# A change to a kernel

A Trainium2 kernel in raw Bass. Each change is traced through the code before it is run; then its result is given, and at the end why.

## The inputs

The reference program's inputs, by name, type and shape:

~~~text
x: float32 [3125, 64]
src: int32 [100000]
dst: int32 [100000]
edge_attr_64: float32 [100000, 64]
edge_type_8: int32 [100000]
edge_weight: float32 [100000]
L0_gnn_W0: float32 [64, 64]
L0_gnn_b0: float32 [64]
L0_gnn_a0: float32 [1, 128]
L0_gnn_ab0: float32 [1]
L0_gnn_W1: float32 [64, 64]
L0_gnn_b1: float32 [64]
L0_gnn_a1: float32 [1, 128]
L0_gnn_ab1: float32 [1]
L0_gnn_W2: float32 [64, 64]
L0_gnn_b2: float32 [64]
L0_gnn_a2: float32 [1, 128]
L0_gnn_ab2: float32 [1]
L1_gnn_u: float32 [16, 64]
L1_gnn_W1a: float32 [128, 128]
L1_gnn_b1a: float32 [128]
L1_gnn_W1b: float32 [128, 64]
L1_gnn_b1b: float32 [64]
L1_gnn_W2a: float32 [192, 128]
L1_gnn_b2a: float32 [128]
L1_gnn_W2b: float32 [128, 64]
L1_gnn_b2b: float32 [64]
L2_gnn_weight: float32 [8, 64, 64]
L2_gnn_self_loop_w: float32 [64, 64]
L3_gnn_W1p: float32 [128, 64]
L3_gnn_b1p: float32 [128]
L3_gnn_W1n: float32 [128, 64]
L3_gnn_b1n: float32 [128]
L3_gnn_W2p: float32 [64, 128]
L3_gnn_b2p: float32 [64]
L3_gnn_W2n: float32 [64, 128]
L3_gnn_b2n: float32 [64]
~~~

## The kernel

This version passes the check below. Parts that the changes do not touch are left out, as marked.

~~~python
import concourse.bass as bass
from concourse import mybir
from contextlib import ExitStack, contextmanager
FP32 = mybir.dt.float32
FP16 = mybir.dt.float16
BF16 = mybir.dt.bfloat16
UINT8 = mybir.dt.uint8
INT32 = mybir.dt.int32
INT16 = mybir.dt.int16
ALU = mybir.AluOpType
ACT = mybir.ActivationFunctionType
AX = mybir.AxisListType
P = 128
N = 3125
E = 100000
D = 64
H = 128
RELS = 8
TN = 125
NT = N // TN
NPAD = NT * P
ET = 784
EPAD = ET * P
NB = 5
NSTEP = NT // NB
BATCH = 4
PRE_JOBS = 8
ET_LOADED = NT * PRE_JOBS * BATCH
CAP = 192
SLOTS = 3
# ... lines 31 to 35 left out
FIELD = H + 3
REC = H + 6
META = REC - H
RING = 3
MARK_SLOTS = 14
FILL = 5
DIRECT = 5
STAGED = PRE_JOBS - DIRECT
PER_LAYER = 36
WIN = 25
NWIN = N // WIN
GROUP_WIN = 5
GROUP = GROUP_WIN * WIN
NGROUP = N // GROUP
COLS = NT * WIN
# ... lines 51 to 69 left out
def weight_sources(d):
    row = lambda a: a.partition_broadcast(P)
    column = lambda a: a.rearrange("(n o) -> n o", o=1)
    at = {}
    for l in range(3):
        at[f"W0{l}"] = d[f"L0_gnn_W{l}"]
        at[f"b_0{l}"] = row(d[f"L0_gnn_b{l}"])
        at[f"a_src{l}"] = row(d[f"L0_gnn_a{l}"][0, :])
        at[f"a_dst{l}"] = row(d[f"L0_gnn_a{l}"][1, :])
        at[f"b_att{l}"] = row(d[f"L0_gnn_ab{l}"])
    at.update({
# ... lines 81 to 88 left out
    return at
# ... lines 90 to 92 left out
    def sem(name):
        held.append(nc.alloc_semaphore(f"{tag}_{name}"))
        return held[-1]
# ... lines 96 to 100 left out
        self.eng, self.sem, self.n = eng, sem, 0
# ... lines 102 to 108 left out
class Program:
    def __init__(self, nc, ctx, dram):
        self.nc, self.ctx, self.dram = nc, ctx, dram
        sb = self.sb
# ... lines 113 to 116 left out
        self.ident16 = sb("ident16", [P, P], FP16)
# ... lines 118 to 125 left out
        self.zero_rec = sb("zero_rec", [P, REC])
# ... lines 127 to 133 left out
        self.table = sb("table", [P, NT, H])
# ... lines 135 to 138 left out
        self.big = sb("big", [P, NT, H])
        self.s_turned = sb("s_turned", [NT, 2, P])
        self.weight = {}
        for name, rows, cols in WEIGHTS:
            self.weight[name] = sb("w_" + name, [rows, cols])
        self.psum = ctx.enter_context(nc.psum_tensor("psum", [P, 8, 512], FP32))
        dram_rows = lambda name, rows, cols: nc.dram_tensor(name, (rows, cols), FP32, kind="Internal").ap()
        self.slots = dram_rows("slots", NSLOT, REC)
        self.recs = nc.dram_tensor("recs", (P, NT * STAGED * BATCH, REC), FP32, kind="Internal").ap()
# ... lines 148 to 152 left out
    def place_slots(self):
        sb = self.sb
        self.slot_lo = sb("slot_lo", [P, NTILE], FP16)
        self.slot_key = sb("slot_key", [P, NTILE], FP16)
# ... lines 157 to 159 left out
    def sb(self, name, shape, dtype=FP32):
        return self.ctx.enter_context(self.nc.sbuf_tensor(name, shape, dtype))
    def psum_cols(self, first_bank, parts, cols):
        flat = self.psum[:, :, :].rearrange("p b c -> p (b c)")
        return flat[0:parts, 512 * first_bank:512 * first_bank + cols]
# ... lines 165 to 168 left out
def setup(k):
    nc, d = k.nc, k.dram
    with ExitStack() as ctx, semaphores(nc, "su") as sem:
        sb = lambda name, shape, dt=FP32: ctx.enter_context(nc.sbuf_tensor(name, shape, dt))
# ... lines 173 to 176 left out
        with nc.Block() as block:
# ... lines 178 to 197 left out
            def _(dve):
                v = nc.vector
                v.memset(k.big[:, :, :], 0.0).then_inc(cleared, 1)
# ... lines 201 to 209 left out
def edge_slots(k, meta):
    nc, d = k.nc, k.dram
    with ExitStack() as ctx, semaphores(nc, "es") as sem:
        sb = lambda name, shape, dt=FP32: ctx.enter_context(nc.sbuf_tensor("es_" + name, shape, dt))
# ... lines 214 to 225 left out
        total, before = sb("total", [P, 1]), sb("before", [P, 2])
        lane_f, tiles_f = sb("lane_f", [P, 1]), sb("tiles_f", [P, 1])
        ps_row, ps_prev = k.psum[0:1, 0, 0:P], k.psum[:, 1, 0:1]
        ps_first, ps_carry = k.psum[:, 2, 0:P], k.psum[:, 3, 0:NT]
        ps_before, ps_all = k.psum[:, 4, 0:1], k.psum[:, 5, 0:1]
        with nc.Block() as block:
# ... lines 232 to 238 left out
            def _(act):
                act.wait_ge(loaded, 4 * 16)
                per = SLOTS * FILL * REC
                flat = k.big[:, :, :].rearrange("p t c -> p (t c)")
# ... lines 243 to 361 left out
class Attention:
    def __init__(self, k):
        nc = k.nc
        self.counts = nc.dram_tensor("edge_counts", (NPAD, NPAD), FP32, kind="Internal").ap()
# ... lines 366 to 371 left out
def edge_keys(k, att, key_s, key_t, base_s, ramp, win_bounds):
    nc, d = k.nc, k.dram
    with ExitStack() as ctx, semaphores(nc, "ek") as sem:
        sb = lambda name, shape, dt=FP32: ctx.enter_context(nc.sbuf_tensor("ek_" + name, shape, dt))
# ... lines 376 to 389 left out
        with nc.Block() as block:
            @block.gpsimd
            def _(pool):
                g = nc.gpsimd
                g.iota(tile_no_i[:, :], pattern=[[1, ET]], base=0, channel_multiplier=0)
                g.iota(first_t_i[:, :], pattern=[[0, 1]], base=0, channel_multiplier=WIN)
# ... lines 396 to 415 left out
            def _(dve):
# ... lines 417 to 422 left out
                chain.link(v.tensor_scalar(first_t[:, 1:2], first_t[:, 0:1], WIN - 1.0, None, ALU.add))
# ... lines 424 to 433 left out
                chain.link(v.scalar_tensor_tensor(key_s[:, 0:ET], hi[:, :], float(WIN), dst[:, :], ALU.mult, ALU.add))
                magic_round(v, chain, window[:, :], dst[:, :], 1.0 / WIN, -0.48)
                chain.link(v.scalar_tensor_tensor(key_s[:, 0:ET], window[:, :], float(COLS - WIN), key_s[:, 0:ET],
# ... lines 437 to 451 left out
                chain.link(v.tensor_scalar(row[:, 2, :], row[:, 1, :], -1.0, None, ALU.add))
                chain.link(v.scalar_tensor_tensor(row[:, 2, :], row[:, 0, :], float(PACK), row[:, 2, :], ALU.mult, ALU.add))
                chain.link(v.tensor_copy(win_bounds[:, :], row[:, 2, :]))
def build_counts(k, att, meta):
    nc = k.nc
    PS_SETS = 3
    with ExitStack() as ctx:
        sb = lambda name, shape, dt=FP32: ctx.enter_context(nc.sbuf_tensor("bc_" + name, shape, dt))
        key_s, key_t = sb("key_s", [P, ET + PAD_TILES]), sb("key_t", [P, ET + PAD_TILES])
        base_s = sb("base_s", [P, NWIN])
        ramp, win_bounds = sb("ramp", [P, COLS], FP16), sb("win_bounds", [1, NWIN], INT32)
        edge_keys(k, att, key_s, key_t, base_s, ramp, win_bounds)
        sem = ctx.enter_context(semaphores(nc, "bc"))
        first_ready, first_used = sem("first_ready"), sem("first_used")
# ... lines 466 to 479 stand in the diff
        side_done, side_taken = sem("side_done"), sem("side_taken")
        scattered = [sem(f"scattered{j}") for j in range(DIRECT)]
        zero_out = sem("zero_out")
        MARK_CHUNKS = [(0, 4)] + [(x, x + 3) for x in range(4, NT, 3)]
        NMARK = len(MARK_CHUNKS)
# ... lines 485 to 491 stand in the diff
        def side_job(g, x):
            if g == 0:
                return x, 6 + x % 2
            at = SIDE_ORDER.index(x)
            return g * SIDES + at + PRE_JOBS - SIDES, 6 + at % 2
        def last_marks(i):
            return NGROUP * SIDES + i + PRE_JOBS - SIDES, 6 + i % 2
        def window_range(eng, at):
            word = eng.value_load(win_bounds[0:1, at:at + 1], min_val=PACK * 0 + 1, max_val=PACK * ET + ET // BUILD)
            bound = "edge_keys bounds it"
            first = nc.s_assert_within(word >> 8, 0, ET, skip_runtime_bounds_check_because=bound)
            return first, nc.s_assert_within(word & (PACK - 1), 1, ET // BUILD, skip_runtime_bounds_check_because=bound)
        def block_count(eng):
# ... lines 505 to 507 left out
        with nc.Block() as block:
            @block.vector
            def _(dve):
                v = nc.vector
                def one_hots(j, first, to_s, to_t, ready):
                    column = lambda a, at: a[:, bass.ds(at, 1)]
                    for u in range(BUILD):
                        t = nc.s_assert_within(first + u, 0, ET + PAD_TILES - 1,
                                               skip_runtime_bounds_check_because="no range ends behind the padding")
                        v.tensor_scalar(to_t[:, u, :], ramp[:, 0:P], column(key_t, t), None, ALU.is_equal)
                        last = v.tensor_scalar(to_s[:, u, :], ramp[:, :], column(key_s, t), column(base_s, j),
                                               ALU.subtract, ALU.is_equal)
                    last.then_inc(ready, 1)
# ... lines 521 to 523 left out
                for at in range(NWIN):
                    first, steps = window_range(dve, at)
                    if at:
                        dve.wait_ge(first_used, at)
                    one_hots(at, first, first_s, first_t, first_ready)
                    before = blocks()
                    with dve.Fori(0, steps) as i:
                        dve.wait_ge(more_used, before + i)
                        dve.sem_inc(fence, 1)
                        one_hots(at, first + (i + 1) * BUILD, more_s, more_t, more_ready)
                    nc.regs_add(done, done, steps)
            @block.tensor
            def _(pe):
                def products(y, from_s, from_t, start, used):
                    for u in range(BUILD):
                        for a, b in ((0, 512), (512, COLS)):
                            last = nc.tensor.matmul(ps[y][:, a:b], from_t[:, u, :], from_s[:, u, a:b],
                                                    start=start and u == 0, stop=True, skip_group_check=True)
                    last.then_inc(used, 1)
                def edge_products(g, j, mark_sum):
                    job, bank = side_job(g, j)
                    pe.wait_ge(attr_in[j], g * 16 + 16)
# ... lines 546 to 552 stand in the diff
                            last.then_inc(summed, 1)
                    last.then_inc(side_done, 1)
                def turn_marks(g, i, job, bank, mark_sum=False):
                    a, b = MARK_CHUNKS[i]
                    pe.wait_ge(above_ready, g + 1)
                    pe.wait_ge(side_taken, job - 1)
                    for t in range(a, b):
                        last = nc.tensor.matmul(k.psum[0:GROUP, bank, (t - a) * P:(t - a + 1) * P], above[:, t, :],
                                                ident[:, :], start=t == a, stop=True, skip_group_check=True)
                        if mark_sum and t == a:
                            last.then_inc(summed, 1)
                    last.then_inc(side_done, 1)
                pe.wait_ge(ident_ready, 1)
                done, blocks = block_count(pe)
# ... lines 567 to 575 stand in the diff
                    with pe.Fori(0, steps) as i:
                        pe.wait_ge(more_ready, before + i)
                        pe.sem_inc(fence, 1)
                        products(y, more_s, more_t, False, more_used)
                    nc.regs_add(done, done, steps)
                    if not sides(g, w):
                        pe.wait_ge(more_used, before + steps)
                        pe.sem_inc(summed, 1)
                    for n, x in enumerate(sides(g, w)):
                        if x < PRE_JOBS:
                            edge_products(g, x, n == 0)
                        else:
                            turn_marks(g - 1, x - PRE_JOBS, *side_job(g, x), n == 0)
                for i in range(NMARK):
                    turn_marks(NGROUP - 1, i, *last_marks(i))
            @block.scalar
# ... lines 592 to 602 stand in the diff
                    if g and j < DIRECT:
                        act.wait_ge(scattered[j], g * (16 * BATCH))
                    if g and j >= DIRECT:
                        act.wait_ge(rec_out[j - DIRECT], g * 16)
                    act.wait_ge(side_done, job + 1)
                    nc.scalar.activation(rec[:, j, :, 0:H], k.psum[:, bank, :].rearrange("p (t c) -> p t c", c=P),
                                         ACT.Copy).then_inc(side_taken, 1)
                    first = (g * PRE_JOBS + j) * BATCH
                    nc.scalar.activation(rec[:, j, :, H:REC], meta[:, first:first + BATCH, :], ACT.Copy)\
                        .then_inc(rec_made, 1)
                def take_marks(g, i, job, bank):
                    a, b = MARK_CHUNKS[i]
                    if i == 0 and g:
                        act.wait_ge(marks_out, g * 16)
                    act.wait_ge(side_done, job + 1)
                    nc.scalar.activation(marks[:, a * P:b * P], k.psum[0:GROUP, bank, 0:(b - a) * P], ACT.Copy)\
# ... lines 619 to 638 stand in the diff
            @block.gpsimd
            def _(pool):
                pool.wait_ge(k.filled, 16 * (NCHUNK // FILL))
                pool.indirect_dma_start(k.slots, bass.IndirectOffsetOnAxis(k.zero_idx[:, 0:1], 0),
                                        k.zero_rec[:, :], None).then_inc(zero_out, 16)
                for g in range(NGROUP):
                    for j in range(DIRECT):
                        first = (g * PRE_JOBS + j) * BATCH
                        if first < ET:
                            pool.wait_ge(rec_made, g * PRE_JOBS + j + 1)
                            for t in range(BATCH):
                                pool.indirect_dma_start(k.slots,
                                                        bass.IndirectOffsetOnAxis(k.idx[:, first + t:first + t + 1], 0),
                                                        rec[:, j, t, :], None).then_inc(scattered[j], 16)
                pool.wait_ge(zero_out, 16)
                for j in range(DIRECT):
                    pool.wait_ge(scattered[j], 16 * BATCH * len(range(j, ET // BATCH, PRE_JOBS)))
            @block.sync
            def _(sp):
# ... lines 658 to 664 stand in the diff
                        first = (g * STAGED + j - DIRECT) * BATCH
                        sp.dma_start(k.recs[:, first:first + BATCH, :], rec[:, j, :, :]).then_inc(rec_out[j - DIRECT], 16)
                def store_marks(g):
                    sp.wait_ge(side_taken, (g + 1) * SIDES + PRE_JOBS if g < NGROUP - 1 else ALL_JOBS)
# ... lines 669 to 675 stand in the diff
                    for j in range(PRE_JOBS):
                        store_rec(g, j)
                        if g + 1 < NGROUP:
# ... lines 679 to 687 stand in the diff
def attention_layer(k, layer, att):
    nc = k.nc
    tag, last_layer = f"a{layer}", layer == 2
    PER_BANK = 7
    spread_first = PER_LAYER - NT
    spread_on = layer < 2
    first_batch = layer * PER_LAYER
    def staged_tile(i):
        i += first_batch
        return (i // STAGED * PRE_JOBS + DIRECT + i % STAGED) * BATCH
    def marks_loaded(g):
        return 16 * (layer * len(range(g % MARK_SLOTS, NGROUP, MARK_SLOTS)) + g // MARK_SLOTS + 1)
    with ExitStack() as ctx, semaphores(nc, tag) as sem:
        sb = lambda name, shape, dt=FP32: ctx.enter_context(nc.sbuf_tensor(f"{tag}_{name}", shape, dt))
        s_all = k.table[:, :, :].rearrange("p t c -> p (t c)")
        shift_2 = k.big[:, :, :].rearrange("p t c -> p (t c)")
        shift_1 = sb("shift_1", [P, NPAD])
        marks, marks_in = att.marks_now, att.marks_in
        s_max, d_group, e_top, e_max = (sb(n, [GROUP, NGROUP]) for n in ("s_max", "d_group", "e_top", "e_max"))
        shifts, shifts_t = sb("shifts", [P, 2 * NGROUP]), sb("shifts_t", [2 * NGROUP, P])
        s_low, s_rest = sb("s_low", [P, NT]), sb("s_rest", [P, NT])
        counts, probs = sb("counts", [P, N]), sb("probs", [P, N])
# ... lines 710 to 719 left out
        moved = sb("moved", [P, RING, BATCH, REC])
# ... lines 721 to 725 left out
        with nc.Block() as block:
            @block.sync
            def _(sp):
                def load_moved(i):
                    if i >= RING:
                        sp.wait_ge(scattered[i % RING], i // RING * (16 * BATCH))
                    first = (i + first_batch) * BATCH
                    sp.dma_start(moved[:, i % RING, :, :], k.recs[:, first:first + BATCH, :]).then_inc(moved_in[i % RING], 16)
                def load_counts(s, c):
                    sp.dma_start(counts[:, chunk[c]], att.counts[s * P:(s + 1) * P, chunk[c]]).then_inc(counts_in[c], 16)
                def load_marks(g):
                    sp.dma_start(marks[:, g % MARK_SLOTS, :], att.marks[g * GROUP:(g + 1) * GROUP, :])\
# ... lines 738 to 742 left out
                with nc.allow_non_contiguous_dma(reason="a few thousand scores"):
                    sp.dma_start(d_group[:, :], att.score_rows[1, :].rearrange("(g p) -> p g", p=P)[0:GROUP, :])\
# ... lines 745 to 747 left out
                for g in range(NGROUP - MARK_SLOTS):
# ... lines 749 to 753 left out
                sp.dma_start(att.shift_rows.rearrange("a (g p) -> (a g) p", p=GROUP), shifts_t[:, 0:GROUP])\
# ... lines 755 to 771 left out
            def _(dve):
# ... lines 773 to 783 left out
                for g in range(NGROUP):
# ... lines 785 to 787 left out
                    products = (shift_1[0:GROUP, :], shift_2[0:GROUP, :])[g % 2]
                    v.tensor_tensor_reduce(out=products, in0=marks[:, g % MARK_SLOTS, :], in1=s_all[0:GROUP, :],
                                           scale=1.0, scalar=0.0, op0=ALU.mult, op1=ALU.max,
                                           accum_out=s_max[:, g:g + 1]).then_inc(marks_used, 1)
                dve.wait_ge(marks_used, NGROUP)
# ... lines 793 to 795 left out
                v.tensor_tensor(shifts[0:GROUP, 0:NGROUP], d_group[:, :], e_max[:, :], ALU.subtract)
                v.scalar_tensor_tensor(shifts[0:GROUP, NGROUP:2 * NGROUP], d_group[:, :], SLOPE, e_max[:, :],
                                       ALU.mult, ALU.subtract).then_inc(shift_step, 1)
                dve.wait_ge(shift_step, 2)
                v.tensor_copy(shifts_t[:, :], k.psum[0:2 * NGROUP, 7, 0:P]).then_inc(shift_step, 1)
                def top(s, c):
                    cols = chunk[c]
                    dve.wait_ge(raised, s * NQ + c + 1)
                    v.scalar_tensor_tensor(tops[:, cols], shift_1[:, cols], s_rest[:, s:s + 1], shift_2[:, cols],
                                           ALU.add, ALU.max).then_inc(topped, 1)
                def mask(s, c):
                    cols = chunk[c]
# ... lines 808 to 810 left out
                    v.scalar_tensor_tensor(probs[:, cols], exps[:, cols], 1.0, counts[:, cols], ALU.min, ALU.mult)\
                        .then_inc(masked, 1)
                def tile(s, first=False):
                    for c in range(NQ):
                        if first:
                            dve.wait_ge(shifts_in[c], 32)
                        top(s, c)
                        if c >= 2 or not first:
# ... lines 819 to 828 left out
                for b in range(0, NT, PER_BANK):
                    dve.wait_ge(turned, b // PER_BANK + 1)
                    n = min(PER_BANK, NT - b)
                    v.tensor_copy(k.acc[0:TN, b:b + n, 0:D + 1],
                                  k.psum[0:TN, b // PER_BANK, 0:n * (D + 1)].rearrange("p (t c) -> p t c", c=D + 1))
            @block.scalar
            def _(act):
                def exponentials(s, c):
                    act.wait_ge(topped, s * NQ + c + 1)
                    act.wait_ge(masked, s * NQ + c + 1)
                    cols = chunk[c]
                    nc.scalar.activation(exps[:, cols], tops[:, cols], ACT.Exp, bias=s_low[:, s:s + 1])\
# ... lines 841 to 846 left out
            def _(pool):
                for i in range(PER_LAYER if spread_on else 0):
                    pool.wait_ge(moved_in[i % RING], i // RING * 16 + 16)
                    for t in range(BATCH):
                        at = staged_tile(i) + t
                        pool.indirect_dma_start(k.slots, bass.IndirectOffsetOnAxis(k.idx[:, at:at + 1], 0),
                                                moved[:, i % RING, t, :], None).then_inc(scattered[i % RING], 16)
                if spread_on:
                    for y in range(RING):
                        pool.wait_ge(scattered[y], 16 * BATCH * len(range(y, PER_LAYER, RING)))
            @block.tensor
            def _(pe):
                pe.wait_ge(shift_step, 1)
                nc.tensor.transpose(k.psum[0:2 * NGROUP, 7, 0:P], shifts[:, :], k.ident[:, :]).then_inc(shift_step, 1)
                def add_up(s, c):
                    pe.wait_ge(masked, s * NQ + c + 1 + NQ)
                    for a in range(CUTS[c], CUTS[c + 1], BANK):
                        b = min(a + BANK, N)
                        last = nc.tensor.matmul(sums[:, a:b], k.z[:, s, 0:D + 1], probs[:, a:b], start=s == 0, stop=True,
                                                skip_group_check=True)
                    last.then_inc(used, 1)
# ... lines 868 to 873 left out
                for t in range(NT):
                    at = (t % PER_BANK) * (D + 1)
                    to, tile = k.psum[0:TN, t // PER_BANK, at:at + D + 1], sums_t[:, t * TN:(t + 1) * TN]
                    if last_layer:
                        last = nc.tensor.transpose(to, tile, k.ident[0:D + 1, 0:D + 1])
                    else:
                        last = nc.tensor.matmul(to, tile, w_next[:, :], start=True, stop=True)
                    if t % PER_BANK == PER_BANK - 1 or t == NT - 1:
                        last.then_inc(turned, 1)
# ... lines 883 to 889 left out
def edge_pass(k, tag, kind, pieces, table, width, cols):
    nc = k.nc
    LOADS, READ_AHEAD = 5, 3
    SPELL_AHEAD, LOOK_AHEAD = 6, 3
    ROW_SLOTS, DST_SLOTS, MSG_SLOTS, SUM_SLOTS = 8, 4, 4, 3
    edges, relations = kind == "edges", kind == "relations"
    HOT_SLOTS = 2 if relations else 8
# ... lines 897 to 904 left out
    with ExitStack() as ctx, semaphores(nc, tag) as sem:
        sb = lambda name, shape, dt=FP32: ctx.enter_context(nc.sbuf_tensor(f"{tag}_{name}", shape, dt))
        described, spelled, hot_made, looked_up = sem("described"), sem("spelled"), sem("hot_made"), sem("looked_up")
        key_taken, rows_taken, msg_made, dst_made = sem("key_taken"), sem("rows_taken"), sem("msg_made"), sem("dst_made")
        added, evacuated, step = sem("added"), sem("evacuated"), sem("step")
# ... lines 910 to 917 left out
        if edges:
            rec = sb("rec", [P, LOADS, FILL * SLOTS, REC])
            sums = sb("sums", [P, SUM_SLOTS, SLOTS, FIELD])
            square = sb("square", [P, 2, SLOTS * P])
        if relations:
            rows = sb("rows", [P, ROW_SLOTS, SLOTS, width])
            key_rows = sb("key_rows", [P, 2, SLOTS * P], FP16)
# ... lines 925 to 927 left out
        else:
            hot_src = sb("hot_src", [P, HOT_SLOTS, SLOTS * P], BF16)
            msg = sb("msg", [P, MSG_SLOTS, SLOTS, cols])
        if kind == "near":
            factor = sb("factor", [P, MSG_SLOTS, SLOTS, 2])
        left_rec, left_f = sb("left_rec", [P, REC]), sb("left_f", [P, 1])
        left_no = sb("left_no", [P, 1], INT32)
        left_row, left_out = sb("left_row", [P, width]), sb("left_out", [P, FIELD])
        left_dst = k.big
        wide = 3 * D if relations else cols
        def key_bank(n):
            return k.psum[:, n % KEY_BANKS, 0:SLOTS * P]
        def row_bank(n):
            if relations:
                return k.psum[:, 2 + 2 * (n % 2):4 + 2 * (n % 2), :]
            return k.psum[:, KEY_BANKS + n % ROW_BANKS, 0:SLOTS * found].rearrange("p (s c) -> p s c", c=found)
        def targets(c):
            first = k.slot_dst[:, c * SLOTS:(c + 1) * SLOTS]
            return bass.AP(first.tensor, first.offset, [[NTILE, P], [1, 2], [1, 2], [0, P]])
        def sum_bank(j):
            return k.psum[:, 6 + j % 2, 0:2 * wide].rearrange("p (w c) -> p w c", c=wide)
        with nc.Block() as block:
            @block.sync
            def _(sp):
# ... lines 952 to 957 left out
                if edges:
                    for b in range(NCHUNK // FILL):
                        if b >= LOADS:
                            sp.wait_ge(rows_taken, (b - LOADS + 1) * FILL)
                        first = b * FILL * SLOTS * P
                        source = k.slots[first:first + FILL * SLOTS * P, :]
                        sp.dma_start(rec[:, b % LOADS, :, :].rearrange("p (c s) f -> p c (s f)", s=SLOTS),
# ... lines 965 to 982 left out
            def _(pool):
                for n, c in enumerate(FETCHES):
                    if n >= ROW_SLOTS:
                        pool.wait_ge(added, FETCHES[n - ROW_SLOTS] + 1)
                    for s in range(SLOTS):
                        at = c * SLOTS + s
                        pool.indirect_dma_start(rows[:, n % ROW_SLOTS, s, 0:width], None, table,
                                                bass.IndirectOffsetOnAxis(k.slot_rel[:, at:at + 1], 0))\
                            .then_inc(rows_in[n % ROW_SLOTS], 16)
                left_count = pool.value_load(k.left_tiles[0:1, 0:1], min_val=1, max_val=EPAD // P)
                with pool.Fori(0, left_count) as i:
                    pool.wait_ge(left_idx, i + 1)
                    pool.sem_inc(fence, 1)
                    pool.indirect_dma_start(left_row[:, :], None, table,
                                            bass.IndirectOffsetOnAxis(left_no[:, 0:1], 0)).then_inc(left_rows, 16)
            @block.vector
            def _(dve):
                v, chain = nc.vector, Chain(dve, step)
                def describe(b):
                    got = rec[:, b % LOADS, :, :]
                    at = slice(b * FILL * SLOTS, (b + 1) * FILL * SLOTS)
                    i, pair = b * FILL % NT, b * FILL // NT
                    dve.wait_ge(rec_in[b % LOADS], 16 * (b // LOADS + 1))
                    first = k.tile_first[:, i:i + FILL, :].rearrange("p t s -> p (t s)")
                    v.tensor_scalar(k.slot_dst[:, at], got[:, :, H + 4], -float(2 * P * pair), None, ALU.add)
                    v.tensor_copy(k.slot_w[:, at, :], got[:, :, H + 1:H + 3])
                    v.scalar_tensor_tensor(k.slot_rel[:, at], got[:, :, H + 3], float(RELS), got[:, :, H + 5],
                                           ALU.mult, ALU.add)
                    chain.link(v.tensor_tensor(k.slot_lo[:, at], got[:, :, H + 3], first, ALU.subtract))
                    v.scalar_tensor_tensor(k.slot_key[:, at], got[:, :, H + 5], float(P), k.slot_lo[:, at],
                                           ALU.mult, ALU.add).then_inc(described, 1)
                def hot_source(c):
# ... lines 1015 to 1018 left out
                    for rel in range(RELS):
                        last = v.tensor_scalar(hot_src[:, n % HOT_SLOTS, rel, :], key_rows[:, n % 2, :],
                                               k.lane[:, rel:rel + 1], None, ALU.is_equal)
                    last.then_inc(hot_made, 1)
# ... lines 1023 to 1038 left out
                def message(c):
                    got = looked(c)
                    if edges:
# ... lines 1042 to 1044 left out
                        v.tensor_tensor(sums[:, c % SUM_SLOTS, :, :], got, rec[:, c // FILL % LOADS, part:part + SLOTS, 0:FIELD],
# ... lines 1046 to 1078 left out
                dve.wait_ge(evacuated, NPAIR)
                left_count = dve.value_load(k.left_tiles[0:1, 0:1], min_val=1, max_val=EPAD // P)
                with dve.Fori(0, left_count) as i:
# ... lines 1082 to 1118 left out
                    for b in range(0, NT, 4):
                        n = min(4, NT - b)
                        bank = k.psum[:, b // 4, :].rearrange("p (t c) -> p t c", c=P)
                        last = v.tensor_tensor(to[:, b:b + n, 0:main], to[:, b:b + n, 0:main], bank[:, 0:n, 0:main], ALU.add)
                    if edges:
                        last = v.tensor_tensor(k.acc[:, :, H:FIELD], k.acc[:, :, H:FIELD],
                                               k.psum[:, 7, 0:NT * 3].rearrange("p (t c) -> p t c", c=3), ALU.add)
                    last.then_inc(left_free, 1)
                dve.wait_ge(left_free, 2)
                if relations:
                    chain.link(v.tensor_tensor(k.table[:, :, 0:D], k.table[:, :, 0:D], k.table[:, :, D:2 * D], ALU.add))
                    v.tensor_tensor(k.acc[:, :, 0:D], k.acc[:, :, 0:D], k.table[:, :, 0:D], ALU.add)
            @block.scalar
            def _(act):
                def take_key(c):
# ... lines 1134 to 1137 left out
                    nc.scalar.activation(key_rows[:, n % 2, :], key_bank(n), ACT.Copy).then_inc(key_taken, 1)
                def take_rows(c):
# ... lines 1140 to 1144 left out
                    nc.scalar.activation(msg[:, n % MSG_SLOTS, 0:2, :], got[:, 0, 0:6 * D].rearrange("p (s c) -> p s c", s=2),
                                         ACT.Copy)
                    nc.scalar.activation(msg[:, n % MSG_SLOTS, 2, :], got[:, 1, 0:3 * D], ACT.Copy).then_inc(msg_made, 1)
# ... lines 1148 to 1168 left out
                def evacuate(j):
                    act.wait_ge(added, (j + 1) * NT)
                    n = min(2, NT - 2 * j)
                    if relations:
                        nc.scalar.activation(k.table[:, 2 * j:2 * j + n, :], sum_bank(j)[:, 0:n, D:3 * D], ACT.Copy)
                    main = D if relations else wide
                    nc.scalar.activation(k.acc[:, 2 * j:2 * j + n, 0:main], sum_bank(j)[:, 0:n, 0:main], ACT.Copy)\
                        .then_inc(evacuated, 1)
                nc.scalar.preload_act_table(ACT.Copy)
# ... lines 1178 to 1193 left out
            def _(pe):
                def spell(c):
# ... lines 1196 to 1201 left out
                    for s in range(SLOTS):
                        at = c * SLOTS + s
                        last = nc.tensor.matmul(key_bank(n)[:, s * P:(s + 1) * P], key[:, at:at + 1].broadcast_to([P, P]),
                                                k.ident16[:, :], start=s == 0, stop=True, skip_group_check=True)
                    last.then_inc(spelled, 1)
                def look_up(c):
# ... lines 1208 to 1213 left out
                    if relations:
                        if n >= 2:
                            pe.wait_ge(msg_made, n - 1)
                        for s in range(SLOTS):
                            to = got[:, s // 2, s % 2 * 3 * D:(s % 2 + 1) * 3 * D]
                            for r in range(RELS):
                                last = nc.tensor.matmul(to, hot_src[:, n % HOT_SLOTS, r, s * P:(s + 1) * P], pieces[:, row, r, :],
                                                        start=s != 1 and r == 0, stop=True, skip_group_check=True)
                    else:
                        if n >= ROW_BANKS:
                            pe.wait_ge(rows_taken, LOOKUPS[n - ROW_BANKS] + 1)
                        for s in range(SLOTS):
                            for piece in range(3):
                                last = nc.tensor.matmul(got[:, s, :], hot_src[:, n % HOT_SLOTS, s * P:(s + 1) * P],
                                                        pieces[:, row, piece, :], start=s == 0 and piece == 0, stop=True,
                                                        skip_group_check=True)
                    last.then_inc(looked_up, 1)
                def add_up(c):
# ... lines 1232 to 1240 left out
                    if i == 0 and j >= 2:
                        pe.wait_ge(evacuated, j - 1)
                    for w in range(min(2, NT - 2 * j)):
                        for s in range(2):
                            if not relations:
                                hot, got, width_now = hot_dst, msg[:, c % MSG_SLOTS, w + s, :], cols
# ... lines 1247 to 1250 left out
                            last = nc.tensor.matmul(sum_bank(j)[:, w, 0:width_now], hot[:, c % DST_SLOTS, w, s, :], got,
                                                    start=i == 0 and w == 0 and s == 0, stop=True,
                                                    skip_group_check=True)
                    last.then_inc(added, 1)
# ... lines 1255 to 1261 left out
                pe.wait_ge(evacuated, NPAIR)
                left_count = pe.value_load(k.left_tiles[0:1, 0:1], min_val=1, max_val=EPAD // P)
                with pe.Fori(0, left_count) as i:
# ... lines 1265 to 1269 left out
                    for t in range(NT):
                        last = nc.tensor.matmul(k.psum[:, t // 4, t % 4 * P:t % 4 * P + main], left_dst[:, t, :],
                                                left_out[:, 0:main], start=t % 4 == 0, stop=True, skip_group_check=True)
                    if edges:
                        for t in range(NT):
                            last = nc.tensor.matmul(k.psum[:, 7, t * 3:t * 3 + 3], left_dst[:, t, :], left_out[:, H:FIELD],
                                                    start=t == 0, stop=True, skip_group_check=True)
                    last.then_inc(left_sum, 1)
class NodePhase:
    def __init__(self, k, tag):
        self.k, self.tag = k, tag
        self.before = self.load = self.store = self.after = None
        self.w_mid = self.w_out = self.mid_bias = None
        self.kdim = self.cols = 0
# ... lines 1284 to 1288 left out
    def build(self):
        k, nc, tag = self.k, self.k.nc, self.tag
        with semaphores(nc, tag) as sem:
# ... lines 1292 to 1301 left out
            width = P if self.cols <= P else 512
            ps_out = k.psum_cols(3 if width > P else 4, P, NB * width).rearrange("p (t c) -> p t c", c=width)
            with nc.Block() as block:
                @block.vector
                def _(dve):
# ... lines 1307 to 1309 left out
                    if self.load:
                        def store_step(i):
# ... lines 1312 to 1314 left out
                            self.store(i, ps_out[:, :, 0:self.cols]).then_inc(stored, 1)
# ... lines 1316 to 1329 left out
                def _(pe):
                    if self.global_bias:
                        nc.tensor.matmul(k.psum[:, 7, 0:1], k.weight["W2a_u"][:, :], k.weight["c_u"][:, :],
                                         start=True, stop=True).then_inc(self.fold_out, 1)
                    if self.load:
                        with pe.Fori(0, NSTEP) as i:
                            pe.wait_ge(staged, i + 1)
                            pe.sem_inc(fence, 1)
                            for j in range(NB):
                                last = nc.tensor.transpose(ps_t[:, j * P:(j + 1) * P],
                                                           k.node_in[:, j, 0:self.kdim], k.ident[:, :])
                            last.then_inc(turned, 1)
# ... lines 1342 to 1344 left out
                            if self.w_mid is not None:
                                for a, b in ((0, 512), (512, NB * P)):
                                    last = nc.tensor.matmul(ps_mid[:, a:b], self.w_mid, k.node_inT[0:self.kdim, a:b],
                                                            start=True, stop=True)
                                last.then_inc(mid_sum, 1)
# ... lines 1350 to 1354 left out
                            for j in range(NB):
                                last = nc.tensor.matmul(ps_out[:, j, 0:self.cols], turned_in[0:rows, j * P:(j + 1) * P],
                                                        self.w_out, start=True, stop=True)
                            last.then_inc(out_sum, 1)
                    if self.least:
                        pe.wait_ge(self.fold_in, 1)
                        nc.tensor.transpose(k.psum[0:1, 7, 0:P], k.per_node[:, 0, 0:1], k.ident[:, :])\
                            .then_inc(self.fold_out, 1)
                        pe.wait_ge(self.fold_in, 2)
                        nc.tensor.matmul(k.psum[:, 7, 256:257], k.ones[0:1, :], k.per_node[0:1, 0, 1:2],
# ... lines 1365 to 1370 left out
                def _(act):
# ... lines 1372 to 1376 left out
                    if self.load:
                        with act.Fori(0, NSTEP) as i:
                            act.wait_ge(turned, i + 1)
                            nc.scalar.activation(k.node_inT[0:self.kdim, :], ps_t[:, :], ACT.Copy).then_inc(copied, 1)
# ... lines 1381 to 1424 left out
def attention_nodes(k, layer, att):
# ... lines 1426 to 1429 left out
        phase.kdim, phase.cols, phase.w_out = D, D, w[f"W0{layer}"][:, :]
# ... lines 1431 to 1437 left out
        phase.before = before
    def after(dve, chain):
# ... lines 1440 to 1448 left out
        v.tensor_reduce(k.per_node[0:1, 0, 1:2], k.psum[0:1, 7, 0:P], AX.X, ALU.min).then_inc(phase.fold_in, 1)
# ... lines 1450 to 1457 left out
    phase.after = after
# ... lines 1459 to 1470 left out
    phase.kdim, phase.cols, phase.w_out = D, H, k.weight["W1a_node"][:, :]
# ... lines 1472 to 1479 left out
    phase.before, phase.after = before, after
# ... lines 1481 to 1487 left out
    phase.kdim, phase.cols, phase.w_out = H, D, k.weight["W1b"][:, :]
# ... lines 1489 to 1506 left out
    phase.before, phase.store = before, store
# ... lines 1508 to 1512 left out
    phase.kdim, phase.cols = 2 * D, D
# ... lines 1514 to 1522 left out
    phase.before, phase.after = before, after
# ... lines 1524 to 1527 left out
def relation_table(k, pieces):
    phase, v = NodePhase(k, "rt"), k.nc.vector
    wide = k.big[:, 0:RELS * D * NB // H, :].rearrange("p t c -> p (t c)").rearrange("p (t c) -> p t c", c=RELS * D)
    phase.kdim, phase.cols, phase.w_out = D, RELS * D, k.weight["Wrel"][:, :]
    phase.load = lambda i: v.tensor_copy(k.node_in[:, :, 0:D], k.x[:, bass.ds(i * NB, NB), :])
    def store(i, ps):
        by_relation = lambda a: a.rearrange("p t (r f) -> p t r f", r=RELS)
        value, rest = by_relation(wide[:, 0:NB:2, :]), by_relation(k.rel_rest[:, :, :])
        to = pieces[:, bass.ds(i * LOOKED_UP, LOOKED_UP), :, :]
        part = lambda j: to[:, :, :, j * D:(j + 1) * D]
        v.tensor_copy(wide[:, :, :], ps).then_inc(phase.inner, 1)
# ... lines 1539 to 1551 left out
    phase.kdim, phase.cols, phase.w_out = D, D, k.weight["Wself"][:, :]
# ... lines 1553 to 1565 left out
    phase.after = after
# ... lines 1567 to 1576 left out
    phase.kdim, phase.cols = 2 * D, 2 * D
# ... lines 1578 to 1588 left out
    phase.before, phase.after = before, after
# ... lines 1590 to 1604 left out
    phase.after = after
# ... lines 1606 to 1622 left out
INTS = ("src", "dst", "dst_rows", "src_rank", "dst_rank", "type_rank")
def program(nc, dram, out):
    with ExitStack() as ctx:
# ... lines 1626 to 1633 left out
        with nc.sbuf_tensor("marks_now", [GROUP, MARK_SLOTS, NPAD], UINT8) as att.marks_now, semaphores(nc, "am") as sem:
# ... lines 1635 to 1640 left out
        with nc.sbuf_tensor("edge_pieces", [P, NT, 3, FIELD], BF16) as pieces:
# ... lines 1642 to 1645 left out
        with nc.sbuf_tensor("rel_pieces", [P, looked_up, RELS, 3 * D], BF16) as pieces:
# ... lines 1647 to 1649 left out
        with nc.sbuf_tensor("near_pieces", [P, NT, 3, D + 2], BF16) as pieces:
# ... lines 1651 to 1653 left out
        with nc.sbuf_tensor("far_pieces", [P, NT, 3, H], BF16) as pieces:
# ... lines 1655 to 1657 left out
def layout(inputs):
# ... lines 1659 to 1677 left out
    attr = np.zeros((EPAD, D), a["edge_attr_64"].dtype)
# ... lines 1679 to 1692 left out
def kernel(**inputs):
# ... lines 1694 to 1697 left out
    dram = {name: nc.dram_tensor("in_" + name, tuple(shape), INT32 if name in INTS else FP32, kind="ExternalInput").ap()
# ... lines 1699 to 1701 left out
    return run(nc, [arrays], core_ids=[0]).results[0]["out"].reshape(NT, P, D)[:, :TN].reshape(N, D)
~~~

## The check

Each version is built for the chip and then run in the instruction-level simulator with its race detector on. The run must end, and the outputs must be finite and agree with the reference within bounds. A version can fail by a data race, a semaphore race, a deadlock, NaN or inf, wrong values, a read of memory that it has not written, or a refusal by the build. The simulator fills memory that was never written with NaN and refuses most reads of bytes that still belong to an earlier tile.

## Change 1, to the kernel above

~~~diff
--- before.py
+++ after.py
@@ -466,14 +466,16 @@
         more_ready, more_used = sem("more_ready"), sem("more_used")
         summed, evacuated, above_ready, fence = sem("summed"), sem("evacuated"), sem("above_ready"), sem("fence")
         ident_ready = sem("ident_ready")
-        counts_out, marks_out = sem("counts_out"), sem("marks_out")
+        counts_out, marks_out = [sem("counts_out0"), sem("counts_out1")], sem("marks_out")
         first_s, first_t = sb("first_s", [P, BUILD, COLS], FP16), sb("first_t", [P, BUILD, P], FP16)
         more_s, more_t = sb("more_s", [P, BUILD, COLS], FP16), sb("more_t", [P, BUILD, P], FP16)
-        counts, above = sb("counts", [P, NT, GROUP]), sb("above", [P, NT, GROUP], FP16)
+        counts, above = sb("counts", [P, 2, NT, 2 * GROUP]), sb("above", [P, NT, GROUP], FP16)
         ident = sb("ident", [P, P], FP16)
         marks = sb("marks", [GROUP, NPAD], UINT8)
         ps = [k.psum_cols(2 * y, P, COLS) for y in range(PS_SETS)]
-        rec, attr = sb("rec", [P, PRE_JOBS, BATCH, REC]), sb("attr", [D, PRE_JOBS, BATCH * P])
+        rec = sb("rec", [P, PRE_JOBS, BATCH, REC])
+        attr_rows = lambda j, a: a[0:D, :, :].rearrange("p t c -> p (t c)")[:, j * BATCH * P:(j + 1) * BATCH * P]
+        attr = [attr_rows(j, k.big) if j < 6 else attr_rows(j - 6, k.h) for j in range(PRE_JOBS)]
         rec_made = sem("rec_made")
         attr_in = [sem(f"attr_in{j}") for j in range(PRE_JOBS)]
         rec_out = [sem(f"rec_out{j}") for j in range(STAGED)]
@@ -485,7 +487,9 @@
         SIDE_AFTER = ((0, 1, 2), (3, 4, 5), (8, 9, 6), (10, 11, 12, 7), (13, 14, 15))
         SIDE_ORDER = [x for after in SIDE_AFTER for x in after]
         SIDES = len(SIDE_ORDER)
-        BACK = (2, 2, 5, 3, 3)
+        def count_cols(g):
+            first = g % 2 * GROUP
+            return counts[:, g // 2 % 2, :, first:first + GROUP]
         ALL_JOBS = NGROUP * SIDES + PRE_JOBS - SIDES + NMARK
         def sides(g, w):
             return [x for x in SIDE_AFTER[w] if x < PRE_JOBS or g > 0]
@@ -546,7 +550,7 @@
                     if job >= 2:
                         pe.wait_ge(side_taken, job - 1)
                     for t in range(BATCH):
-                        last = nc.tensor.matmul(k.psum[:, bank, t * P:(t + 1) * P], attr[:, j, t * P:(t + 1) * P],
+                        last = nc.tensor.matmul(k.psum[:, bank, t * P:(t + 1) * P], attr[j][:, t * P:(t + 1) * P],
                                                 k.weight["W1a_edge"][:, :], start=t == 0, stop=True,
                                                 skip_group_check=True)
                         if mark_sum and t == 0:
@@ -567,9 +571,9 @@
                 for at in range(NWIN):
                     g, w = at // GROUP_WIN, at % GROUP_WIN
                     _, steps = window_range(pe, at)
-                    y = w % PS_SETS
-                    if at + 1 > BACK[w]:
-                        pe.wait_ge(evacuated, at + 1 - BACK[w])
+                    y = at % PS_SETS
+                    if at >= PS_SETS:
+                        pe.wait_ge(evacuated, at + 1 - PS_SETS)
                     pe.wait_ge(first_ready, at + 1)
                     products(y, first_s, first_t, True, first_used)
                     before = blocks()
@@ -592,11 +596,12 @@
             def _(act):
                 def take_window(g, w):
                     act.wait_ge(summed, g * GROUP_WIN + w + 1)
-                    if w == 0 and g:
-                        act.wait_ge(counts_out, g * 16)
-                        act.wait_ge(above_ready, g)
-                    nc.scalar.activation(counts[:, :, w * WIN:(w + 1) * WIN],
-                                         ps[w % PS_SETS].rearrange("p (t c) -> p t c", c=WIN), ACT.Copy)\
+                    if w == 0 and g % 2 == 0 and g >= 4:
+                        act.wait_ge(counts_out[g // 2 % 2], g // 4 * 16)
+                        act.wait_ge(above_ready, g - 2)
+                    nc.scalar.activation(count_cols(g)[:, :, w * WIN:(w + 1) * WIN],
+                                         ps[(g * GROUP_WIN + w) % PS_SETS].rearrange("p (t c) -> p t c", c=WIN),
+                                         ACT.Copy)\
                         .then_inc(evacuated, 1)
                 def take_rec(g, j):
                     job, bank = side_job(g, j)
@@ -619,20 +624,16 @@
                         .then_inc(side_taken, 1)
                 def find_above(g):
                     act.wait_ge(evacuated, (g + 1) * GROUP_WIN)
-                    nc.scalar.activation(above[:, :, :], counts[:, :, :], ACT.Sign).then_inc(above_ready, 1)
+                    nc.scalar.activation(above[:, :, :], count_cols(g), ACT.Sign).then_inc(above_ready, 1)
                 nc.scalar.preload_act_table(ACT.Copy)
                 for g in range(NGROUP):
                     for w in range(GROUP_WIN):
-                        if w >= 2 or g == 0:
-                            take_window(g, w)
+                        take_window(g, w)
                         for x in sides(g, w):
                             if x < PRE_JOBS:
                                 take_rec(g, x)
                             else:
                                 take_marks(g - 1, x - PRE_JOBS, *side_job(g, x))
-                        if w == 1 and g:
-                            take_window(g, 0)
-                            take_window(g, 1)
                     find_above(g)
                 for i in range(NMARK):
                     take_marks(NGROUP - 1, i, *last_marks(i))
@@ -658,7 +659,7 @@
                 by_source = att.counts.rearrange("(t p) c -> p t c", p=P)
                 def load_attr(g, j):
                     first = (g * PRE_JOBS + j) * (BATCH * P)
-                    sp.dma_start(attr[:, j, :], k.dram["edge_attr_64"][:, first:first + BATCH * P]).then_inc(attr_in[j], 16)
+                    sp.dma_start(attr[j], k.dram["edge_attr_64"][:, first:first + BATCH * P]).then_inc(attr_in[j], 16)
                 def store_rec(g, j):
                     sp.wait_ge(rec_made, g * PRE_JOBS + j + 1)
                     if j >= DIRECT:
@@ -669,7 +670,9 @@
                     sp.dma_start(att.marks[g * GROUP:(g + 1) * GROUP, :], marks[:, :]).then_inc(marks_out, 16)
                 def store_counts(g):
                     sp.wait_ge(evacuated, (g + 1) * GROUP_WIN)
-                    sp.dma_start(by_source[:, :, g * GROUP:(g + 1) * GROUP], counts[:, :, :]).then_inc(counts_out, 16)
+                    y, first = g // 2 % 2, g // 2 * 2 * GROUP
+                    cols = (g + 1) * GROUP - first
+                    sp.dma_start(by_source[:, :, first:first + cols], counts[:, y, :, 0:cols]).then_inc(counts_out[y], 16)
                 for j in range(PRE_JOBS):
                     load_attr(0, j)
                 for g in range(NGROUP):
@@ -679,9 +682,12 @@
                             load_attr(g + 1, j)
                     if g:
                         store_marks(g - 1)
-                    store_counts(g)
+                    if g % 2 or g == NGROUP - 1:
+                        store_counts(g)
                 store_marks(NGROUP - 1)
-                sp.wait_ge(counts_out, 16 * NGROUP)
+                pairs = (NGROUP + 1) // 2
+                for y in range(2):
+                    sp.wait_ge(counts_out[y], 16 * len(range(y, pairs, 2)))
                 sp.wait_ge(marks_out, 16 * NGROUP)
                 for j in range(STAGED):
                     sp.wait_ge(rec_out[j], 16 * NGROUP)
~~~

### Trace

1. The hunks, in order.
 - Semaphores and buffers: `counts_out` becomes two semaphores. `counts` grows from `[P, NT, GROUP]` to `[P, 2, NT, 2 * GROUP]`. `attr` loses its own buffer and becomes views of `k.big` (j 0 to 5) and `k.h` (j 6, 7).
 - `BACK` goes and `count_cols(g)` arrives.
 - `edge_products` reads `attr[j][:, ...]` as stationary operand.
 - PE window loop: `y = at % PS_SETS`, with the wait on `evacuated` recomputed.
 - `take_window`: new guard, new destination, new PSUM set.
 - `find_above` reads `count_cols(g)`, and windows are now taken strictly in order.
 - `load_attr` writes `attr[j]`.
 - `store_counts` stores two groups at a time, and the final waits follow.

2. PSUM sets. `ps[y]` covers banks 2y and 2y+1, so three sets fill banks 0 to 5, and side jobs use banks 6 and 7. Window at=3 reuses set 0 and waits `evacuated` >= 1, which is window 0. At=62 waits for 60, so window 59 is out, and 59 % 3 = 62 % 3 = 2. At=124 waits for 122, which is window 121, with 121 % 3 = 1 = 124 % 3. ACT reads `(g * GROUP_WIN + w) % PS_SETS`, the same number as `at % PS_SETS`. In-order taking makes the k-th increment of `evacuated` belong to window k-1. Closed.

3. Can the new ACT order deadlock with PE? `summed` for a window comes with the first matmul of its first side job, which waits `side_taken >= job - 1`. Those earlier jobs are taken by ACT after earlier windows. For g=1, w=0, job 8 needs `side_taken` 7, and group 0 gives 8. For g=1, w=2, `turn_marks(0, 0, ...)` needs `above_ready` 1, which `find_above(0)` gave before ACT entered group 1. PE at=5 needs `evacuated` 3, reached within group 0. No cycle appears.

4. The `counts` ring. Groups 0 and 1 use slot 0, groups 2 and 3 slot 1, group 4 slot 0 again. `take_window(4, 0)` waits `counts_out[0]` >= 4 // 4 * 16 = 16 (pair 0 stored) and `above_ready` >= 2 (`find_above` of groups 0 and 1 done). Group 6 waits `counts_out[1]` >= 16. Group 8 waits `counts_out[0]` >= 32, pairs 0 and 2. Group 24 waits `counts_out[0]` >= 96: pairs 0, 2, 4, 6, 8 and 10 make six stores. Odd groups write the other half of a slot already claimed. Closed by `act.wait_ge(counts_out[g // 2 % 2], g // 4 * 16)`.

5. Can two stores share one semaphore in flight? The Trainium skill's DMA page warns that two DMAs in flight on one semaphore make intermediate counts ambiguous. Pair 2 is issued only after `evacuated` 30, and ACT reached group 4 only after `counts_out[0]` was 16. One store per semaphore is in flight. At the end there are 13 pairs: `len(range(0, 13, 2))` = 7 and `len(range(1, 13, 2))` = 6, matching the stores on each slot.

6. Store extents. For g=1: `first` 0, `cols` 250, after `evacuated` 10. For g=24: slot 0, `first` 3000, `cols` 125, ending at 3125 = N. SP reaches the pair-0 store after `store_marks(0)`, which needs `side_taken` 24, supplied by groups 0 and 1 (8 + 16). Nothing there depends on group 4, so ACT's new wait is met.

7. `above` is rewritten by `find_above(g)` after ACT has taken every mark chunk of group g-1 within group g, each take waiting `side_done`. PE's reads are therefore over. Input and output are both `[P, 25, 125]`. Closed.

8. Space. `counts` goes from 12,500 to 50,000 bytes per partition, and `attr` gives back 16,384, a net 21,116 bytes. The total cannot be formed from the printed lines. The attention layer has its own large buffers, with `marks_now` alone at 44,800 bytes.

9. Views of `k.big`. A row holds 25 * 128 = 3,200 floats; j=5 ends at 3,072. On reuse, `load_attr(g + 1, j)` follows `store_rec(g, j)`, which waits `rec_made`. ACT makes that record after `side_done`, so PE has finished with the old columns. Reuse inside this block is ordered. The shape and other users of `k.h` are on lines left out.

10. Who else touches `k.big` before the first `load_attr`? `setup` has `v.memset(k.big[:, :, :], 0.0).then_inc(cleared, 1)`. `edge_slots` has, on ACT, `per = SLOTS * FILL * REC` and `flat = k.big[:, :, :].rearrange("p t c -> p (t c)")`. So the zeros in `k.big` feed the fill of `k.slots`, with `per` = 3 * 5 * 134 = 2,010 columns a row. The DMA calls themselves are on lines left out, but their count is visible: `pool.wait_ge(k.filled, 16 * (NCHUNK // FILL))`.

11. Is the fill finished before SP writes `k.big`? The only printed wait on `k.filled` stands in `build_counts`, on the Pool queue, before the first scatter into `k.slots`. The semaphore belongs to `k`, not to the "es" set, so the fill is meant to run on beyond `edge_slots`. It is large: each DMA moves 128 * 2,010 * 4 bytes, about 1 MB.

12. What does SP wait for? Its block goes from `by_source = ...` through function definitions to `for j in range(PRE_JOBS): load_attr(0, j)`, and the whole path is printed. `load_attr` is a bare `sp.dma_start(attr[j], ...)` with no wait. Pool's wait does not hold SP back, since both queues start the block together and nothing passes from Pool to SP before these loads. For j=0 the load writes `k.big` rows 0 to 63, columns 0 to 511; j=1 to 3 continue to column 2,047. Columns 0 to 2,009 are the fill's source.

13. Could DMA order protect it? The same skill page says nothing orders DMAs across engines and that the completion semaphore is the available order. The fill was issued from ACT and the load from SP. The old `attr` was a private buffer, so no order was needed before. The consequence is a write to fill-source bytes unordered with the fill's reads, which could also put edge attributes into slots meant to be zero. A wait hidden in `edge_slots` or `edge_keys` would close this, but Pool's later wait would then be redundant.

14. Weighing. The PSUM rotation, the `counts` ring, the stores and the final counts all close. The open fault is `load_attr(0, 0..3)` overwriting `k.big` while the fill of `k.slots` may still read it, with `k.filled` awaited only by Pool. It lies at the very start of `build_counts`, ahead of any wrong value. The forecast is a data race on `k.big`; space and the unseen users of `k.h` are lesser doubts.

Verdict before the run: it fails with a data race (chance of passing: 20 in 100).

### Result

The version failed with a data race.

~~~text
RaceCondition: Single-core race (core 0)
WRITE(big) without proper synchronization with prior op READ(big) that updates fl_filled to 1040, but this WRITE only waited on fl_filled >= 0. Both are SDMA packets (numbered per (queue, engine) ring, over the whole run, in the order their producers registered them): prior is packets on HWDGE queue of Activation (qActDynamicHW) engines 0,1,2,3,4,5,6,7,8,9,10,11,12,13,14,15 (#64 on engine 0); current is packets on HWDGE queue of SP (qSPDynamicHW) engines 0,1,2,3,4,5,6,7,8,9,10,11,12,13,14,15 (#49 on engine 0): different DMA queues, and nothing but a waited semaphore orders packets across queue [cut]
Prior Instruction I-214 : ACT DMACopy out=[dt.float32@slots_set+16465920:[[2010, 128], [1, 2010]]] in=[dt.float32@big_set:[[3200, 128], [1, 2010]]] queue=qActDynamicHW mode=Copy oob_is_err=True cce_op=AluOpType.bypass single_packet=False ant_dge_precooked=True  update:S[fl_filled]+=16
Current Instruction I-25735 :  SP DMACopy out=[dt.float32@big_set:[[3200, 64], [1, 512]]] in=[dt.float32@in_edge_attr_64_set:[[102400, 64], [1, 512]]] queue=qSPDynamicHW mode=Copy oob_is_err=True cce_op=AluOpType.bypass single_packet=False ant_dge_precooked=False  update:S[bc_attr_in0]+=16
~~~

## Trying a fix

Steps 11 to 13 found it. The prior `READ(big)` by I-214 raises `fl_filled` to 1040, or 65 fills; I-25735, the j=0 `load_attr`, waited for 0. The message is cut mid-sentence. SP needs Pool's full-count wait before its first load.

~~~diff
--- before.py
+++ after.py
@@ -674,4 +674,5 @@
                     cols = (g + 1) * GROUP - first
                     sp.dma_start(by_source[:, :, first:first + cols], counts[:, y, :, 0:cols]).then_inc(counts_out[y], 16)
+                sp.wait_ge(k.filled, 16 * (NCHUNK // FILL))
                 for j in range(PRE_JOBS):
                     load_attr(0, j)
~~~

The wait precedes every load on SP, so all fill reads of `k.big` end before the first overwrite, and later loads inherit the order. The fills were issued from ACT in an earlier block and depend on nothing in this one, so a deadlock is unlikely. What remains is `k.h`, whose shape and other users are on left-out lines, and total space. The PSUM and `counts` rings recount correctly, so a pass is likely. Chance of passing: 80 in 100.

The patched version passed the check.

The pass confirms that waiting for the full `k.filled` count removes the race; the patched version was not run on a chip. It cures the fault and keeps every view. It gives up overlap between the fills and all of SP's first loads, also j=4 to 7, which write outside columns 0 to 2009 of `k.big`. Issuing those four before the wait would hold back less. That the fills "depend on nothing in this one" is a guess at left-out lines.

## Why change 1 failed

The rule is in the message and on the Trainium skill's DMA page: only an awaited completion semaphore orders two DMAs from different HWDGE queues, here Activation's and SP's. In the kernel before the change, the private `attr` buffer protected the same unwaited loads.

By that page a chip gives no order either: a fill DMA still reading could copy edge attributes into slots meant to be zero. Whether the two overlap in time on a chip was not run.

The trace in hindsight. Steps 10 to 12 decided it and hold. Step 10 inferred the fill DMAs from left-out lines, and step 11 guessed from the semaphore's owner that the fill outlives `edge_slots`; the message bears out both. Step 3 ties every `summed` to a side job's first matmul; window 4 of group 0 has no side job and gets it from `pe.sem_inc(summed, 1)`, which leaves the step's conclusion as it was. Steps 8 and 9 left space and the other users of `k.h` open. The patched version keeps the larger `counts` and the views of `k.big` and `k.h`, so the check accepts them. It also keeps the PSUM rotation, the `counts` ring and the paired stores that steps 2 to 6 closed.

To carry over. When a private DMA destination is replaced by a view of a shared buffer, list the earlier DMAs that may still read or write that buffer, and check that the queue issuing the new write waits on their completion semaphore; a wait on another queue does not count unless something passes it on.
